# A change to a kernel

A Trainium2 kernel in raw Bass. Each change is traced through the code before it is run; then its result is given, and at the end why.

## The inputs

The reference program's inputs, by name, type and shape:

~~~text
x: float32 [16, 56, 256]
ctx_1024: float32 [16, 1500, 128]
mask_BxS2_bf1: bool [16, 1500]
L0_xattn_Wq: float32 [256, 2048]
L0_xattn_Wk: float32 [128, 1024]
L0_xattn_Wv: float32 [128, 1024]
L0_xattn_Wo: float32 [2048, 256]
L0_ffn_factors: float32 [8, 256, 256]
L0_ffn_bias: float32 [256]
L1_xattn_Wq: float32 [256, 2048]
L1_xattn_Wk: float32 [128, 2048]
L1_xattn_Wv: float32 [128, 2048]
L1_xattn_Wo: float32 [2048, 256]
L1_xattn_gq: float32 [128]
L1_xattn_gk: float32 [128]
L1_ffn_w_router: float32 [256, 16]
L1_ffn_we1: float32 [16, 256, 128]
L1_ffn_we3: float32 [16, 256, 128]
L1_ffn_we2: float32 [16, 128, 256]
L1_ffn_ws1: float32 [256, 512]
L1_ffn_ws3: float32 [256, 512]
L1_ffn_ws2: float32 [512, 256]
~~~

## The kernel

This version passes the check below. Parts that the changes do not touch are left out, as marked.

~~~python
from collections import namedtuple
from contextlib import ExitStack
import concourse.bass as bass
from concourse import mybir
F32 = mybir.dt.float32
F32R = mybir.dt.float32r
BF16 = mybir.dt.bfloat16
U8 = mybir.dt.uint8
ALU = mybir.AluOpType
ACT = mybir.ActivationFunctionType
AX = mybir.AxisListType
B, QS, D = 16, 56, 256
S, C = 1500, 128
H, HD, G0 = 16, 128, 8
KT, NT = 125, 12
QW, HALF = H * QS, H * QS // 2
TT, NTT = 112, 8
KC = D // 128
RANK, E, HS = 8, 16, 512
NEXP = E + HS // 128
# ... lines 21 to 23 left out
MASKED = 32768.0
SCALE = float(HD) ** -0.5
MC, NMC = 500, 3
QBLK = 8
NG = 4
DVE_G = 3
STEPS = ["MMMMM"] * 2 + ["MMMMMA"] * 2 + ["MMMMNNA", "NNNNNA", "NNNNNAA", "TNNNNNA"] + ["NNNNNA"] * 2 + ["NNNNNAA", "NNNNA"]
SIDE = "".join(STEPS)
NSIDE = len(SIDE)
# ... lines 33 to 39 stand in the diff
    eng.wait_ge(sem, value)
def side_number(k):
    return SIDE[:k].count(SIDE[k])
def side_done(s, batch, k):
    if SIDE[k] == "A":
        return s.side_act, SIDE_A * batch + SIDE[:k + 1].count("A")
    return s.side_dve, SIDE_V * batch + sum(x != "A" for x in SIDE[:k + 1])
def layer_norm_vector(dve, m, s):
    for j in range(NTT):
# ... lines 49 to 55 left out
    dve.reciprocal(m.rstd[:, :], m.std[:, :]).then_inc(s.ln_rstd, 1)
    dve.wait_ge(s.ln_rstd, 1)
    for j in range(NTT):
        dve.tensor_scalar(m.xn[:, j, :], m.x[:, j, :], m.meanvar[:, j, 0:1], m.rstd[:, j:j + 1],
                          ALU.subtract, ALU.mult).then_inc(s.xn, 1)
# ... lines 61 to 68 left out
class Banks:
    def __init__(self, jobs, sems, count=8):
        self.jobs, self.sems, self.count = jobs, sems, count
    def number(self, n):
        return sum(j[0] == self.jobs[n][0] for j in self.jobs[:n + 1])
    def wait_free(self, pe, n):
        if n >= self.count:
            pe.wait_ge(self.sems[self.jobs[n - self.count][0]], self.number(n - self.count))
def before_attention(nc, m, a, tag, sem):
# ... lines 78 to 80 left out
    jobs += [("dve", "gram", g) for g in range(DVE_G)]
# ... lines 82 to 85 left out
    with ExitStack() as ctx:
        sb = lambda n, sh, dt: ctx.enter_context(nc.sbuf_tensor(f"{tag}_{n}", sh, dt))
        bk = [ctx.enter_context(nc.psum_tensor(f"{tag}_bk{i}", [128, 512], F32)) for i in range(8)]
        wqT = sb("wqT", [HD, H, D], F32)
# ... lines 90 to 93 left out
        msum = sb("msum", [KT, B], F32)
        masku = sb("masku", [KT, B, NT], U8)
        maskf = sb("maskf", [KT, B, NT], F32)
        block = ctx.enter_context(nc.Block())
        @block.sync
        def _(sp):
# ... lines 100 to 107 left out
            sp.dma_start(m.row_of[:, :, :], a.row_of).then_inc(s.ld_const, 16)
            sp.dma_start(m.pick[:, :, :], a.pick).then_inc(s.ld_const, 16)
        @block.scalar
        def _(act):
            layer_norm_scalar(act, m, s)
            act.wait_ge(s.ld_w1, 32)
            act.activation(m.norm_hi[:, DVE_G * 512:], wk1[:, :], ACT.Copy).then_inc(s.w_hi, 1)
            for n, (who, kind, i) in enumerate(jobs):
# ... lines 116 to 119 left out
                elif kind == "gram":
                    act.wait_ge(s.ready, n + 1)
                    act.activation(m.norm_hi[:, 512 * i:512 * i + 512], bank[:, :], ACT.Copy).then_inc(s.g_hi, 1)
                elif kind == "turn":
                    act.wait_ge(s.ready, n + 1)
                    act.activation(m.xnT[:, i // 2, HALF * (i % 2):HALF * (i % 2) + HALF], bank[:, 0:HALF],
                                   ACT.Copy).then_inc(s.on_act, 1)
                elif who == "act":
                    act.wait_ge(s.ready, n + 1)
                    h, half = i // 2, i % 2
                    act.activation(m.qs[:, 8 * half:8 * half + 8, h, :],
                                   bank[:, 0:HALF].rearrange("p (b q) -> p b q", q=QS), ACT.Copy).then_inc(s.on_act, 1)
        @block.vector
        def _(dve):
# ... lines 134 to 139 left out
            dve.tensor_scalar(m.mask_bias[:, :, :], masku[:, :, :], MASKED, -MASKED, ALU.mult, ALU.add).then_inc(s.const, 1)
# ... lines 141 to 144 left out
            dve.tensor_tensor(m.norm_lo[:, DVE_G * 512:], wk1[:, :], m.norm_hi[:, DVE_G * 512:].bitcast(F32),
                              ALU.subtract).then_inc(s.const, 1)
            for n, (who, kind, i) in enumerate(jobs):
                bank = bk[n % 8]
                if who != "dve":
                    continue
# ... lines 151 to 156 left out
                elif kind == "valid":
                    dve.tensor_scalar(m.valid[:, :], bank[:, 0:B], 1.0, None, ALU.min).then_inc(s.on_dve, 1)
                else:
                    h, half = i // 2, i % 2
                    dve.tensor_copy(m.qs[:, 8 * half:8 * half + 8, h, :],
                                    bank[:, 0:HALF].rearrange("p (b q) -> p b q", q=QS)).then_inc(s.on_dve, 1)
        @block.tensor
        def _(pe):
            for n, (who, kind, i) in enumerate(jobs):
# ... lines 166 to 174 left out
                elif kind == "gram":
# ... lines 176 to 181 left out
                elif kind == "valid":
                    pe.wait_ge(s.mcount, 2)
                    pe.wait_ge(s.const, 1)
                    last = pe.matmul(bank[:, 0:B], m.ones[0:KT, :], msum[:, :], start=True, stop=True)
                elif kind == "turn":
# ... lines 187 to 193 left out
                else:
                    if i == 0:
                        pe.wait_ge(s.on_act, 12)
                    h, half = i // 2, i % 2
                    for kc in range(KC):
                        last = pe.matmul(bank[:, 0:HALF], fold[:, h, kc, :], m.xnT[:, kc, HALF * half:HALF * half + HALF],
                                         start=kc == 0, stop=kc == KC - 1)
                last.then_inc(s.ready, 1)
def attention(nc, m, a, tag, sem, first):
# ... lines 203 to 212 stand in the diff
        psum = lambda n, sh: ctx.enter_context(nc.psum_tensor(f"{tag}_{n}", sh, F32))
        land = sb("land", [C, S], F32)
        chi = [sb(f"chi{i}", [C, S], F32R) for i in range(2)]
        clo = [sb(f"clo{i}", [C, S], F32R) for i in range(2)]
        nat = sb("nat", [KT, NT, C], F32)
        nhi = [sb(f"nhi{i}", [KT, NT, C], F32R) for i in range(2)]
        nlo = [sb(f"nlo{i}", [KT, NT, C], F32R) for i in range(2)]
        qhi = [sb(f"qhi{i}", [C, QW], F32R) for i in range(2)]
        qlo = [sb(f"qlo{i}", [C, QW], F32R) for i in range(2)]
        P = [sb(f"probs{i}", [KT, QW], F32) for i in range(NP)]
        phi = [sb(f"phi{i}", [KT, QW], F32R) for i in range(NP)]
        plo = [sb(f"plo{i}", [KT, QW], F32R) for i in range(NP)]
        acc = sb("acc", [KT, QW], F32)
        inv = sb("inv", [QBLK, TT], F32)
        if first:
            masku = sb("masku", [TT, S], U8)
            mrow = sb("mrow", [TT, S], BF16)
            mx = sb("mx", [TT, QBLK, NMC], F32)
            negmax = sb("negmax", [TT, QBLK], F32)
# ... lines 232 to 248 stand in the diff
            else:
                eng.wait_ge(s.p_lo1, NT * b + t + 1)
        def batches(eng, body):
            body(0, 0, True, True)
            body(1, 1, True, True)
            with eng.Fori(1, B // 2 - 1) as i:
                body(2 * i, 0, True, True)
                body(2 * i + 1, 1, True, True)
            body(B - 2, 0, True, False)
            body(B - 1, 1, False, False)
# ... lines 259 to 263 left out
        def _(sp):
            def load_land(b):
                need(sp, s.ctx_lo, b)
                sp.dma_start(land[:, :], a.ctxT[:, bass.ds(b, 1), :]).then_inc(s.ld_land, 16)
            def load_nat(b, par):
                if first:
                    need(sp, s.side_dve, SIDE_V * b)
                else:
                    need(sp, s.nat_lo, b)
                sp.dma_start(nat[:, :, :], a.ctxN[bass.ds(b, 1), :, :, :]).then_inc(s.ld_nat, 16)
            def load_mask(b):
                need(sp, s.mask_row, b)
                sp.dma_start(masku[:, :], a.mask[bass.ds(b, 1), :].to_broadcast([TT, S])).then_inc(s.ld_mask, 16)
            def body(b, par, nxt, nxt2):
                if nxt:
                    load_nat(b + 1, 1 - par)
                if nxt2:
                    load_land(b + 2)
                    if first:
                        load_mask(b + 2)
            load_land(0)
            load_nat(0, 0)
            if first:
                load_mask(0)
            load_land(1)
            if first:
                load_mask(1)
            batches(sp, body)
        @block.scalar
# ... lines 293 to 299 stand in the diff
            def nat_high(b, par):
                act.wait_ge(s.ld_nat, 16 * (b + 1))
                need(act, s.pv, NT * (b - 1))
                act.activation(nhi[par][:, :, :], nat[:, :, :], ACT.Copy).then_inc(s.nat_hi, 1)
            def norms(b, par, k):
                t = side_number(k)
# ... lines 306 to 335 stand in the diff
                dst = m.qs[:, bass.ds(b, 1), :, :].rearrange("p o (a h) q -> p (o a) (h q)", a=2)
                if first:
                    act.activation(dst, psO[:, :, 0:HALF], ACT.Copy, scale=m.valid[:, bass.ds(b, 1)]).then_inc(s.o_raw, 1)
                else:
                    act.activation(dst, psO[:, :, 0:HALF], ACT.Copy).then_inc(s.o_raw, 1)
            def body(b, par, nxt, nxt2):
                for t in range(NT):
                    if t == NT - LAG and nxt2:
# ... lines 344 to 348 left out
                    if first and nxt:
                        for k in range(STEP_AT[t], STEP_AT[t + 1]):
                            if SIDE[k] == "A":
# ... lines 352 to 357 left out
            if first:
                for k in range(NSIDE):
                    if SIDE[k] == "A":
# ... lines 361 to 365 left out
        def _(pool):
            def low_parts(b, par):
                pool.wait_ge(s.ctx_hi, b + 1)
                pool.tensor_tensor(clo[par][:, :], land[:, :], chi[par][:, :].bitcast(F32), ALU.subtract).then_inc(s.ctx_lo, 1)
                if first:
                    pool.wait_ge(s.q_hi, b + 1)
                    pool.tensor_tensor(qlo[par][:, :], m.qs[:, bass.ds(b, 1), :, :].rearrange("p o h q -> p (o h q)"),
# ... lines 373 to 377 left out
            def mask_row(b):
                pool.wait_ge(s.ld_mask, 16 * (b + 1))
                if not (isinstance(b, int) and b == 0):
                    q, v = side_done(s, b - 1, SIDE.rindex("M"))
                    pool.wait_ge(q, v)
                pool.sem_inc(s.pool_passed, 1)
                pool.tensor_scalar(mrow[:, :], masku[:, :], MASKED, -MASKED, ALU.mult, ALU.add).then_inc(s.mask_row, 1)
            def prob_low(b, par, t):
                pool.wait_ge(s.p_hi, NT * b + t + 1)
# ... lines 387 to 393 stand in the diff
                else:
                    pool.wait_ge(s.acc, (NT - 1) * b + t - 1)
                    pool.tensor_tensor(acc[:, :], acc[:, :], P[t % NP][:, :], ALU.add).then_inc(s.acc, 1)
            def body(b, par, nxt, nxt2):
                for t in range(NT):
                    if POOL_LO and t % 2 == 0:
                        prob_low(b, par, t)
                    if t > 0:
# ... lines 402 to 404 left out
                    if t == 2 and nxt and first:
                        nat_low(b + 1, 1 - par)
                    if t == 8 and first and nxt2:
                        mask_row(b + 2)
            low_parts(0, 0)
            if first:
                nat_low(0, 0)
                mask_row(0)
                mask_row(1)
            batches(pool, body)
        @block.vector
        def _(dve):
            def max_chunk(b, par, k):
                i = side_number(k)
                j, c = i // NMC, i % NMC
                dve.wait_ge(s.side_pe, NSIDE * b + k + 1)
# ... lines 421 to 427 stand in the diff
                if i == QBLK * NMC - 1:
                    q, v = side_done(s, b, k)
                    dve.wait_ge(q, v)
# ... lines 431 to 438 stand in the diff
                i = side_number(k)
                t, g = i // DVE_G, i % DVE_G
                if i == 0:
                    dve.wait_ge(s.nat_lo, b + 1)
                    dve.scalar_tensor_tensor(nat[:, :, :], nat[:, :, :], 2.0, nhi[par][:, :, :].bitcast(F32),
                                             ALU.mult, ALU.subtract).then_inc(s.xq, 1)
# ... lines 445 to 451 stand in the diff
                                                    msq[:, t, 4 * g + c:4 * g + c + 1])
                last.then_inc(s.side_dve, 1)
            def side_job(b, par, k):
                {"M": max_chunk, "N": norms, "T": spread_shift}[SIDE[k]](b, par, k)
            def norms_out(b):
                dve.wait_ge(s.side_dve, SIDE_V * (b + 1))
                dve.wait_ge(s.side_act, SIDE_A * (b + 1))
                dst = m.rk[:, bass.ds(b, 1), :, :].rearrange("p o t h -> p (o t) h")
                dve.tensor_scalar(dst[:, :, 0:12], msq[:, :, :], 1.0 / HD, RMS_EPS, ALU.mult, ALU.add).then_inc(s.rk_pre, 1)
                dve.tensor_scalar(dst[:, :, 12:16], msqa[:, :, :], 1.0 / HD, RMS_EPS, ALU.mult, ALU.add).then_inc(s.rk_pre, 1)
# ... lines 462 to 468 stand in the diff
            def prob_low(b, par, t):
                dve.wait_ge(s.p_hi, NT * b + t + 1)
                dve.tensor_tensor(plo[t % NP][:, :], P[t % NP][:, :], phi[t % NP][:, :].bitcast(F32),
                                  ALU.subtract).then_inc(s.p_lo1, 1)
            def nat_low(b, par):
                dve.wait_ge(s.nat_hi, b + 1)
                dve.tensor_tensor(nlo[par][:, :, :], nat[:, :, :], nhi[par][:, :, :].bitcast(F32),
                                  ALU.subtract).then_inc(s.nat_lo, 1)
            def query_low(b, par):
# ... lines 478 to 491 stand in the diff
                    if not first:
                        for tile in ahead(b, par, t, nxt):
                            scale_scores(*tile)
# ... lines 495 to 503 stand in the diff
                        elif nxt:
                            prob_low(b + 1, 1 - par, 0)
                        if nxt and t == 3:
                            nat_low(b + 1, 1 - par)
                        if nxt and t == 6:
                            query_low(b + 1, 1 - par)
                        continue
                    jobs = [k for k in range(STEP_AT[t], STEP_AT[t + 1]) if SIDE[k] != "A" and k > 0] if nxt else []
# ... lines 512 to 517 left out
                if first and nxt:
                    norms_out(b + 1)
            if first:
                for k in range(NSIDE):
                    if SIDE[k] != "A":
                        side_job(0, 0, k)
                norms_out(0)
            else:
                nat_low(0, 0)
                query_low(0, 0)
                for t in range(LAG):
# ... lines 529 to 540 stand in the diff
                        pe.wait_ge(s.q_lo, b + 1)
# ... lines 542 to 563 stand in the diff
                    low_done(pe, b, t)
                    pe.wait_ge(s.p_hi, NT * b + t + 1)
                    if t == 0:
                        pe.wait_ge(s.nat_lo, b + 1)
                        need(pe, s.o_raw, b)
                cols = slice(HALF * half, HALF * half + HALF)
                out = psO[:, half, 0:HALF]
                pe.matmul(out, nlo[par][:, t, :], phi[t % NP][:, cols], start=t == 0, stop=False)
                pe.matmul(out, nhi[par][:, t, :], plo[t % NP][:, cols], start=False, stop=False)
# ... lines 573 to 603 stand in the diff
                                     start=True, stop=True)
                elif kind == "T":
                    pe.wait_ge(s.negmax, b + 1)
                    last = pe.transpose(bank[0:QBLK, 0:TT], negmax[:, :], m.ident[0:TT, 0:TT])
                else:
                    t, g = (i // DVE_G, i % DVE_G) if kind == "N" else (i, DVE_G)
                    keys, cols = slice(KT * t, KT * t + KT), slice(512 * g, 512 * g + 512)
                    if kind == "A":
                        if t == 0:
                            pe.wait_ge(s.ctx_lo, b + 1)
                        pe.matmul(bank[0:KT, :], clo[par][:, keys], m.norm_hi[:, cols], start=True, stop=False)
                    pe.matmul(bank[0:KT, :], chi[par][:, keys], m.norm_lo[:, cols], start=kind == "N", stop=False)
                    last = pe.matmul(bank[0:KT, :], chi[par][:, keys], m.norm_hi[:, cols], start=False, stop=True)
                last.then_inc(s.side_pe, 1)
            def body(b, par, nxt, nxt2):
                start = isinstance(b, int) and b == 0
                for t in range(NT):
                    jobs = list(range(STEP_AT[t], STEP_AT[t + 1])) if first and nxt else []
                    def side_jobs(count):
                        for k in jobs[:count]:
# ... lines 624 to 635 stand in the diff
                    values_half(b, par, t, 1)
                    side_jobs(len(jobs))
            if first:
                for k in range(NSIDE):
                    side_job(0, 0, k)
            for t in range(LAG):
# ... lines 642 to 649 stand in the diff
    s = semaphores(sem, tag, ["ld_x", "ld_wv", "ld_wo", "ld_fac", "ld_bias", "ld_wq", "ld_wk", "ld_g", "ready", "on_act", "on_dve", "fac",
                 "gain", "rk_std", "rk_inv", "q", "sq", "ms", "std", "rinv", "qn", "qf", "q_out", "bias"])
    jobs = [("act", "vo", i) for i in range(8)]
    jobs += [("act", "outT", i) for i in range(4)]
    jobs += [("dve", "out", i) for i in range(4)]
    jobs += [("act", "turn", i) for i in range(4)]
    jobs += [("dve", "ffn", j) for j in range(NTT)]
    jobs += [("act", "turn2", i) for i in range(4)]
    banks = Banks(jobs, {"act": s.on_act, "dve": s.on_dve})
    with ExitStack() as ctx:
# ... lines 660 to 662 left out
        wo = sb("wo", [HD, H, D], F32)
        vo = sb("vo", [C, H, D], F32)
        yT = m.xnT
        fac = sb("fac", [128, KC, RANK, D], F32)
        fsum = sb("fsum", [128, KC, D], F32)
        bias = sb("bias", [TT, D], F32)
# ... lines 669 to 672 left out
        sq = [sb(f"sq{i}", [HD, HALF], F32) for i in range(2)]
        std = [sb(f"std{i}", [HD, HALF], F32) for i in range(2)]
        qn = [sb(f"qn{i}", [HD, HALF], F32) for i in range(2)]
# ... lines 676 to 679 left out
        def _(sp):
# ... lines 681 to 684 left out
            sp.dma_start(bias[:, :], a.bias.to_broadcast([TT, D])).then_inc(s.ld_bias, 16)
# ... lines 686 to 689 left out
        def _(act):
            for n, (who, kind, i) in enumerate(jobs):
# ... lines 692 to 696 left out
                if who != "act":
                    continue
# ... lines 699 to 702 left out
                elif kind == "outT":
                    act.activation(yT[:, i // 2, HALF * (i % 2):HALF * (i % 2) + HALF], bank[:, 0:HALF],
                                   ACT.Copy).then_inc(s.on_act, 1)
                else:
                    act.activation(m.xnT[:, i // 2, HALF * (i % 2):HALF * (i % 2) + HALF], bank[:, 0:HALF],
                                   ACT.Copy).then_inc(s.on_act, 1)
            for n in range(NQ + 3):
                if n < NQ:
                    act.wait_ge(s.q, n + 1)
                    need(act, s.ms, n - 1)
                    act.activation(sq[n % 2][:, :], bk[n % 4][:, 0:HALF], ACT.Square).then_inc(s.sq, 1)
                if 1 <= n <= NQ:
                    act.wait_ge(s.ms, n)
                    need(act, s.rinv, n - 2)
                    act.activation(std[(n - 1) % 2][:, :], bk[4 + (n - 1) % 2][:, 0:HALF], ACT.Sqrt, bias=m.eps[:, 0:1],
                                   scale=1.0 / HD).then_inc(s.std, 1)
                if n >= 3:
                    k = n - 3
                    act.wait_ge(s.qf, k + 1)
                    act.activation(m.qs[:, 8 * (k % 2):8 * (k % 2) + 8, k // 2, :],
                                   bk[6 + k % 2][:, 0:HALF].rearrange("p (b q) -> p b q", q=QS), ACT.Copy).then_inc(s.q_out, 1)
        @block.vector
        def _(dve):
# ... lines 726 to 729 left out
            dve.tensor_scalar(gain[:, :], gains[:, 0:1], gains[:, 1:2], SCALE, ALU.mult, ALU.mult).then_inc(s.gain, 1)
            for n, (who, kind, i) in enumerate(jobs):
                bank = bk[n % 8]
                if kind == "turn" and i == 0:
# ... lines 734 to 737 left out
                    dve.tensor_tensor(m.x[:, :, :], m.x[:, :, :], bias[:, :].unsqueeze(1).to_broadcast([TT, NTT, D]),
                                      ALU.add).then_inc(s.bias, 1)
                    dve.wait_ge(s.rk_std, 1)
                    dve.reciprocal(m.rk[:, :, :, :], m.rk[:, :, :, :]).then_inc(s.rk_inv, 1)
# ... lines 742 to 744 left out
                if who != "dve":
                    continue
                dve.wait_ge(s.ready, n + 1)
                if kind == "out":
                    dve.tensor_tensor(m.x[:, 2 * i:2 * i + 2, :], bank[0:TT, :].rearrange("p (j d) -> p j d", d=D),
                                      m.x[:, 2 * i:2 * i + 2, :], ALU.add).then_inc(s.on_dve, 1)
                else:
                    if i == 0:
                        dve.wait_ge(s.bias, 1)
                    dve.scalar_tensor_tensor(m.x[:, i, :], bank[0:TT, 0:D], float(RANK) ** -0.5, m.x[:, i, :],
                                             ALU.mult, ALU.add).then_inc(s.on_dve, 1)
            dve.wait_ge(s.gain, 1)
            for n in range(NQ):
                dve.wait_ge(s.std, n + 1)
                need(dve, s.qf, n - 1)
                dve.reciprocal(qn[n % 2][:, :], std[n % 2][:, :]).then_inc(s.rinv, 1)
                dve.wait_ge(s.rinv, n + 1)
                dve.scalar_tensor_tensor(qn[n % 2][:, :], bk[n % 4][:, 0:HALF], gain[:, 0:1], qn[n % 2][:, :],
                                         ALU.mult, ALU.mult).then_inc(s.qn, 1)
        @block.tensor
        def _(pe):
            for n, (who, kind, i) in enumerate(jobs):
                bank = bk[n % 8]
                banks.wait_free(pe, n)
                if kind == "vo":
# ... lines 770 to 772 left out
                    for c in range(2):
                        last = pe.matmul(bank[:, D * c:D * c + D], wvT[:, i, :], wo[:, 2 * i + c, :], start=True, stop=True)
                elif kind == "outT":
                    if i == 0:
                        pe.wait_ge(s.on_act, 8)
                    for h in range(H):
                        last = pe.matmul(bank[:, 0:HALF], vo[:, h, 128 * (i // 2):128 * (i // 2) + 128],
                                         m.qs[:, 8 * (i % 2):8 * (i % 2) + 8, h, :], start=h == 0, stop=h == H - 1)
                elif kind == "out":
# ... lines 782 to 786 left out
                elif kind in ("turn", "turn2"):
# ... lines 788 to 793 left out
                else:
# ... lines 795 to 797 left out
                    for kc in range(KC):
                        last = pe.matmul(bank[0:TT, 0:D], m.xnT[:, kc, TT * i:TT * i + TT], fsum[:, kc, :],
# ... lines 800 to 805 left out
            for n in range(NQ + 3):
                if n < NQ:
                    need(pe, s.qn, n - 3)
                    for kc in range(KC):
                        last = pe.matmul(bk[n % 4][:, 0:HALF], wq[:, kc, HD * (n // 2):HD * (n // 2) + HD],
                                         m.xnT[:, kc, HALF * (n % 2):HALF * (n % 2) + HALF], start=kc == 0, stop=kc == KC - 1)
                    last.then_inc(s.q, 1)
                if 1 <= n <= NQ:
                    pe.wait_ge(s.sq, n)
                    need(pe, s.std, n - 2)
                    pe.matmul(bk[4 + (n - 1) % 2][:, 0:HALF], m.ones[:, :], sq[(n - 1) % 2][:, :],
                              start=True, stop=True).then_inc(s.ms, 1)
                if n >= 3:
                    k = n - 3
                    pe.wait_ge(s.qn, k + 1)
                    need(pe, s.q_out, k - 1)
                    pe.matmul(bk[6 + k % 2][:, 0:HALF], wkT[:, k // 2, :], qn[k % 2][:, :], start=True, stop=True).then_inc(s.qf, 1)
def after_attention(nc, m, a, out, tag, sem):
# ... lines 824 to 831 left out
    with ExitStack() as ctx:
# ... lines 833 to 835 left out
        wo = sb("wo", [HD, H, D], F32)
        vo = sb("vo", [C, H, D], F32)
        yT = m.xnT
        wr = sb("wr", [128, KC, E], F32)
        tri = sb("tri", [TT, E, E], F32)
        lmax = sb("lmax", [TT, NTT], F32)
        lsub = sb("lsub", [TT, NTT, E], F32)
        ex = sb("ex", [TT, NTT, E], F32)
        cmp = sb("cmp", [TT, NTT, E, E], F32)
        rank = [sb(f"rank{i}", [TT, NTT, E], F32) for i in range(2)]
        sel = sb("sel", [TT, NTT, E], F32)
# ... lines 847 to 850 left out
        we = [sb(f"we{i}", [128, 2 * KC * 128 + D], F32) for i in range(2)]
        silu = [sb(f"silu{i}", [128, HALF], F32) for i in range(2)]
# ... lines 853 to 861 left out
        def _(sp):
# ... lines 863 to 865 left out
            sp.dma_start(tri[:, :, :], a.tri.to_broadcast([TT, E, E])).then_inc(s.ld_r, 16)
            def body(e, par):
                need(sp, s.y, 4 * (e - 1))
                sp.dma_start(we[par][:, :], a.experts[bass.ds(e, 1), :, :]).then_inc((s.ld_e0, s.ld_e1)[par], 16)
# ... lines 870 to 874 left out
        def _(act):
            for n, (who, kind, i) in enumerate(jobs):
                if kind == "turn" and i == 0:
                    layer_norm_scalar(act, m, s)
                if who != "act":
                    continue
# ... lines 881 to 884 left out
                elif kind == "outT":
                    act.activation(yT[:, i // 2, HALF * (i % 2):HALF * (i % 2) + HALF], bank[:, 0:HALF],
                                   ACT.Copy).then_inc(s.on_act, 1)
                else:
                    act.activation(m.xnT[:, i // 2, HALF * (i % 2):HALF * (i % 2) + HALF], bank[:, 0:HALF],
                                   ACT.Copy).then_inc(s.on_act, 1)
            act.wait_ge(s.logit, 2)
            act.activation(ex[:, :, :], lsub[:, :, :], ACT.Exp).then_inc(s.exp, 1)
            def body(e, par):
                for half in range(2):
                    act.wait_ge(s.h1, 2 * e + half + 1)
                    need(act, s.hid, 2 * e + half - 1)
                    act.activation(silu[half][:, :], bk[half][:, 0:HALF], ACT.Silu).then_inc(s.silu, 1)
            experts(act, body)
        @block.vector
        def _(dve):
            for n, (who, kind, i) in enumerate(jobs):
# ... lines 902 to 905 left out
                if who != "dve":
                    continue
                dve.wait_ge(s.ready, n + 1)
                if kind == "out":
                    dve.tensor_tensor(m.x[:, 2 * i:2 * i + 2, :], bank[0:TT, :].rearrange("p (j d) -> p j d", d=D),
                                      m.x[:, 2 * i:2 * i + 2, :], ALU.add).then_inc(s.on_dve, 1)
                else:
                    lg = bank[0:TT, 0:NTT * E].rearrange("p (j e) -> p j e", e=E)
                    dve.tensor_reduce(lmax[:, :], lg, AX.X, ALU.max).then_inc(s.logit, 1)
                    dve.wait_ge(s.logit, 1)
                    dve.tensor_tensor(lsub[:, :, :], lg, lmax[:, :].unsqueeze(2).to_broadcast([TT, NTT, E]),
# ... lines 917 to 919 left out
            other = ex[:, :, :].unsqueeze(2).to_broadcast([TT, NTT, E, E])
            own = ex[:, :, :].unsqueeze(3).to_broadcast([TT, NTT, E, E])
# ... lines 922 to 927 left out
            dve.tensor_tensor(cmp[:, :, :, :], cmp[:, :, :, :], tri[:, :, :].unsqueeze(1).to_broadcast([TT, NTT, E, E]),
                              ALU.mult).then_inc(s.rt, 1)
# ... lines 930 to 934 left out
            dve.scalar_tensor_tensor(sel[:, :, :], rank[0][:, :, :], TOPK - 0.5, ex[:, :, :], ALU.is_lt, ALU.mult).then_inc(s.rt, 1)
# ... lines 936 to 938 left out
            dve.reciprocal(rtop[:, :], top[:, :]).then_inc(s.rt, 1)
            dve.wait_ge(s.rt, 9)
            dve.scalar_tensor_tensor(cw[:, :, 0:E], sel[:, :, :], TOPK / (TOPK + 1.0),
                                     rtop[:, :].unsqueeze(2).to_broadcast([TT, NTT, E]), ALU.mult, ALU.mult).then_inc(s.cw, 1)
            dve.memset(cw[:, :, E:NEXP], 1.0 / (TOPK + 1.0)).then_inc(s.cw, 1)
            dve.wait_ge(s.cw, 2)
            def body(e, par):
                for half in range(2):
                    dve.wait_ge(s.silu, 2 * e + half + 1)
                    dve.wait_ge(s.h3, 2 * e + half + 1)
                    need(dve, s.y, 4 * (e - 1))
                    dve.tensor_tensor(hid[par][:, HALF * half:HALF * half + HALF], bk[2 + half][:, 0:HALF], silu[half][:, :],
                                      ALU.mult).then_inc(s.hid, 1)
                need(dve, s.add, NTT * (e - 1))
                dve.tensor_copy(cwe[par][:, :], cw[:, :, bass.ds(e, 1)].rearrange("p j o -> p (j o)")).then_inc(s.cwe, 1)
                dve.wait_ge(s.cwe, e + 1)
                need(dve, s.add, NTT * e)
                for j in range(NTT):
                    dve.wait_ge(s.y, 4 * e + j // 2 + 1)
                    dve.scalar_tensor_tensor(m.x[:, j, :], bk[4 + j // 2][0:TT, D * (j % 2):D * (j % 2) + D],
                                             cwe[par][:, j:j + 1], m.x[:, j, :], ALU.mult, ALU.add).then_inc(s.add, 1)
            experts(dve, body)
        @block.tensor
        def _(pe):
            for n, (who, kind, i) in enumerate(jobs):
                bank = bk[n % 8]
                banks.wait_free(pe, n)
                if kind == "vo":
# ... lines 967 to 969 left out
                    for c in range(2):
                        last = pe.matmul(bank[:, D * c:D * c + D], wvT[:, 2 * i + c, :], wo[:, 2 * i + c, :], start=True, stop=True)
                elif kind == "outT":
                    if i == 0:
                        pe.wait_ge(s.on_act, 8)
                    for h in range(H):
                        last = pe.matmul(bank[:, 0:HALF], vo[:, h, 128 * (i // 2):128 * (i // 2) + 128],
                                         m.qs[:, 8 * (i % 2):8 * (i % 2) + 8, h, :], start=h == 0, stop=h == H - 1)
                elif kind == "out":
# ... lines 979 to 983 left out
                elif kind == "turn":
# ... lines 985 to 990 left out
                else:
                    pe.wait_ge(s.on_act, 16)
                    pe.wait_ge(s.ld_r, 32)
                    for j in range(NTT):
                        for kc in range(KC):
                            last = pe.matmul(bank[0:TT, E * j:E * j + E], m.xnT[:, kc, TT * j:TT * j + TT], wr[:, kc, :],
# ... lines 997 to 999 left out
            def body(e, par):
                pe.wait_ge((s.ld_e0, s.ld_e1)[par], 16 * (e // 2 + 1))
                w = we[par]
                for half in range(2):
                    need(pe, s.silu, 2 * e + half - 1)
                    for kc in range(KC):
                        last = pe.matmul(bk[half][:, 0:HALF], w[:, 128 * kc:128 * kc + 128],
                                         m.xnT[:, kc, HALF * half:HALF * half + HALF], start=kc == 0, stop=kc == KC - 1)
                    last.then_inc(s.h1, 1)
                    need(pe, s.hid, 2 * e + half - 1)
                    for kc in range(KC):
                        last = pe.matmul(bk[2 + half][:, 0:HALF], w[:, 256 + 128 * kc:384 + 128 * kc],
                                         m.xnT[:, kc, HALF * half:HALF * half + HALF], start=kc == 0, stop=kc == KC - 1)
                    last.then_inc(s.h3, 1)
                for j in range(NTT):
                    if j % 2 == 0:
                        pe.wait_ge(s.hid, 2 * e + (1 if j < 4 else 2))
                        need(pe, s.add, NTT * (e - 1) + j + 2)
                    last = pe.matmul(bk[4 + j // 2][0:TT, D * (j % 2):D * (j % 2) + D], hid[par][:, TT * j:TT * j + TT],
                                     w[:, 512:512 + D], start=True, stop=True)
# ... lines 1020 to 1022 left out
def build(nc, a, out):
    with ExitStack() as ctx:
# ... lines 1025 to 1027 left out
        m.qs = sb("qs", [128, B, H, QS], F32)
        m.rk = sb("rk", [KT, B, NT, H], F32)
        m.ident = sb("ident", [128, 128], F32)
        m.ones = sb("ones", [128, 128], F32)
        m.row_of = sb("row_of", [128, QBLK, QBLK], F32)
        m.pick = sb("pick", [QBLK, QBLK, 128], F32)
        m.eps = sb("eps", [128, 1], F32)
        def with_norm_buffers(run, *args):
            with ExitStack() as inner:
                add = lambda n, sh: inner.enter_context(nc.sbuf_tensor(f"{args[0]}_{n}", sh, F32))
                if run is before_attention:
                    m.x = add("x", [TT, NTT, D])
                m.xn, m.xnT = add("xn", [TT, NTT, D]), add("xnT", [128, KC, QW])
# ... lines 1041 to 1043 left out
        with ExitStack() as only:
            for_first = lambda n, sh, dt: only.enter_context(nc.sbuf_tensor(n, sh, dt))
            m.ones8 = for_first("ones8", [QBLK, KT], F32R)
            m.diag = for_first("diag", [QBLK, QW], F32)
            m.mask_bias = for_first("mask_bias", [KT, B, NT], F32)
            m.valid = for_first("valid", [128, B], F32)
# ... lines 1050 to 1053 left out
        m.x = sb("x", [TT, NTT, D], F32)
# ... lines 1055 to 1057 left out
def kernel(**inputs):
# ... lines 1059 to 1071 left out
    side = lambda w: w.reshape(-1, 2, 128, 128).transpose(0, 2, 1, 3).reshape(-1, 128, 256)
    arrays = {
# ... lines 1074 to 1080 left out
        "row_of": c(np.broadcast_to(np.eye(8, dtype=np.float32), (128, 8, 8))),
        "pick": np.repeat(np.eye(8, dtype=np.float32)[:, :, None], 128, axis=2),
# ... lines 1083 to 1086 left out
        "bias": i["L0_ffn_bias"].reshape(1, 256),
# ... lines 1088 to 1092 left out
        "experts": c(np.concatenate([side(w1), side(w3), w2], axis=2)),
# ... lines 1094 to 1102 left out
~~~

## The check

Each version is built for the chip and then run in the instruction-level simulator with its race detector on. The run must end, and the outputs must be finite and agree with the reference within bounds. A version can fail by a data race, a semaphore race, a deadlock, NaN or inf, wrong values, a read of memory that it has not written, or a refusal by the build. The simulator fills memory that was never written with NaN and refuses most reads of bytes that still belong to an earlier tile.

## Change 1, to the kernel above

~~~diff
--- before.py
+++ after.py
@@ -33,7 +33,10 @@
 STEP_AT = [sum(len(x) for x in STEPS[:t]) for t in range(NT + 1)]
 SIDE_V = sum(x != "A" for x in SIDE)
 SIDE_A = SIDE.count("A")
-assert (SIDE.count("M"), SIDE.count("N"), SIDE_A) == (QBLK * NMC, NT * DVE_G, NT) and NSIDE % 2 == 1
+ORDER = [("S", 0, 0), ("S", 0, 1), ("S", 1, 0), ("S", 1, 1), ("D", 0, 0), ("E", 0, 0), ("E", 0, 1)]
+ORDER += [("S", t, half) for t in range(2, NT) for half in range(2)]
+assert len(ORDER) % 3 == 0
+assert (SIDE.count("M"), SIDE.count("N"), SIDE_A) == (QBLK * NMC, NT * DVE_G, NT)
 def need(eng, sem, value):
     if isinstance(value, int) and value <= 0:
         return
@@ -203,10 +206,11 @@
     s = semaphores(sem, tag, [
         "ld_land", "ld_nat", "ld_mask", "ctx_hi", "ctx_lo", "q_hi", "q_lo", "nat_hi", "nat_lo", "xq", "mask_row",
         "scores", "scaled", "probs", "p_hi", "p_lo0", "p_lo1", "pv", "acc", "den", "inv", "spread", "o_raw", "o_done",
-        "side_pe", "side_dve", "side_act", "negmax", "rk_pre", "dve_passed", "pool_passed"])
-    consumed = s.probs if first else s.scaled
+        "side_pe", "side_dve", "side_act", "negmax", "rk_pre", "dve_passed", "pool_passed",
+        "act_passed"])
     LAG = 1 if first else 2
     NP = 2 if first else 3
+    PIECES = 2 if first else 1
     POOL_LO = NT // 2 if first else 0
     with ExitStack() as ctx:
         sb = lambda n, sh, dt: ctx.enter_context(nc.sbuf_tensor(f"{tag}_{n}", sh, dt))
@@ -232,17 +236,32 @@
             shift = [sb(f"shift{i}", [QBLK, QW], F32R) for i in range(2)]
             msq = sb("msq", [KT, NT, 12], F32)
             msqa = sb("msqa", [KT, NT, 4], F32)
-            side = [psum(f"side{i}", [128, 512]) for i in range(2)]
+            side = [psum(f"side{i}", [128, 512]) for i in range(3)]
+            slots = psum("slots", [128, 3, 512])
         else:
             scaled = [sb(f"scaled{i}", [KT, QW], F32) for i in range(2)]
             norm_banks = psum("norm", [128, 2, 512])
-        slots = psum("slots", [128, 2, 2, 512])
+            slots = psum("slots", [128, 2, 2, 512])
         psO = psum("psO", [128, 2, 512])
         block = ctx.enter_context(nc.Block())
-        def slot_of(par, t):
-            return (par, 1 - par)[t] if first and t < 2 else (par + 1 + t) % 2 if first else t % 2
-        def norm_slot(par):
-            return slots[:, par, :, :] if first else norm_banks[:, :, :]
+        def bank_of(kind, t, half):
+            return slots[:, ORDER.index((kind, t, half)) % 3, :]
+        def wait_bank(pe, b, kind, t, half):
+            at = ORDER.index((kind, t, half)) - 3
+            while True:
+                if at < 0:
+                    b, at = b - 1, at + len(ORDER)
+                if isinstance(b, int) and b < 0:
+                    return
+                kind, t, half = ORDER[at]
+                if kind == "S" and isinstance(b, int) and b == B:
+                    at -= 3
+                    continue
+                if kind == "S":
+                    return need(pe, s.probs, 2 * (NT * b + t) + half + 1)
+                if not (isinstance(b, int) and b == 0):
+                    return pe.wait_ge(*((s.inv, b) if kind == "D" else (s.o_done, 2 * b - 1 + half)))
+                at -= 3
         def low_done(eng, b, t):
             if POOL_LO:
                 eng.wait_ge((s.p_lo0, s.p_lo1)[t % 2], POOL_LO * b + t // 2 + 1)
@@ -293,7 +312,7 @@
         def _(act):
             def high_parts(b, par):
                 act.wait_ge(s.ld_land, 16 * (b + 1))
-                need(act, s.scores, NT * (b - 1))
+                need(act, s.scores, PIECES * NT * (b - 1))
                 act.activation(chi[par][:, :], land[:, :], ACT.Copy).then_inc(s.ctx_hi, 1)
                 act.activation(qhi[par][:, :], m.qs[:, bass.ds(b, 1), :, :].rearrange("p o h q -> p (o h q)"),
                                ACT.Copy).then_inc(s.q_hi, 1)
@@ -306,30 +325,28 @@
                 act.wait_ge(s.side_pe, NSIDE * b + k + 1)
                 if t == 0:
                     need(act, s.rk_pre, 2 * b)
-                bank = side[(k + par) % 2]
+                bank = side[k % 3]
                 for c in range(4):
                     sq = bank[0:KT, 128 * c:128 * c + 128]
                     last = act.activation(sq, sq, ACT.Square, accum_out=msqa[:, t, c:c + 1])
                 last.then_inc(s.side_act, 1)
             def exp(b, par, t):
-                if first:
-                    act.wait_ge(s.scores, NT * b + t + 1)
-                    src = slots[0:KT, slot_of(par, t), :, 0:HALF]
-                else:
-                    act.wait_ge(s.scaled, NT * b + t + 1)
-                    src = scaled[t % 2][:, :].rearrange("p (a c) -> p a c", a=2)
                 need(act, s.pv, NT * b + t + 1 - NP)
                 if t >= NP:
                     need(act, s.acc, (NT - 1) * b + max(1, t - NP))
                 else:
                     need(act, s.acc, (NT - 1) * b + t + 1 - NP)
-                dst = P[t % NP][:, :].rearrange("p (a c) -> p a c", a=2)
-                if first:
-                    bias = m.mask_bias[:, bass.ds(b, 1), t].rearrange("p o -> p o")
-                    act.activation(dst, src, ACT.Exp, bias=bias).then_inc(s.probs, 1)
-                else:
-                    act.activation(dst, src, ACT.Exp).then_inc(s.probs, 1)
-                act.wait_ge(s.probs, NT * b + t + 1)
+                for i in range(PIECES):
+                    if first:
+                        act.wait_ge(s.scores, 2 * (NT * b + t) + i + 1)
+                        act.sem_inc(s.act_passed, 1)
+                        bias = m.mask_bias[:, bass.ds(b, 1), t].rearrange("p o -> p o")
+                        act.activation(P[t % NP][:, HALF * i:HALF * i + HALF], bank_of("S", t, i)[0:KT, 0:HALF], ACT.Exp,
+                                       bias=bias).then_inc(s.probs, 1)
+                    else:
+                        act.wait_ge(s.scaled, NT * b + t + 1)
+                        act.activation(P[t % NP][:, :], scaled[t % 2][:, :], ACT.Exp).then_inc(s.probs, 1)
+                act.wait_ge(s.probs, PIECES * (NT * b + t + 1))
                 act.activation(phi[t % NP][:, :], P[t % NP][:, :], ACT.Copy).then_inc(s.p_hi, 1)
             def values_out(b):
                 act.wait_ge(s.pv, NT * b + NT)
@@ -387,7 +404,7 @@
                 pool.tensor_tensor(plo[t % NP][:, :], P[t % NP][:, :], phi[t % NP][:, :].bitcast(F32),
                                    ALU.subtract).then_inc(s.p_lo0, 1)
             def add(b, par, t):
-                pool.wait_ge(s.probs, NT * b + t + 1)
+                pool.wait_ge(s.probs, PIECES * (NT * b + t + 1))
                 if t == 1:
                     need(pool, s.den, b)
                     pool.tensor_tensor(acc[:, :], P[0][:, :], P[1][:, :], ALU.add).then_inc(s.acc, 1)
@@ -421,7 +438,7 @@
                 if i == 0:
                     dve.wait_ge(s.mask_row, b + 1)
                     need(dve, s.negmax, b)
-                bank = side[(k + par) % 2][0:TT, 0:MC]
+                bank = side[k % 3][0:TT, 0:MC]
                 dve.sem_inc(s.dve_passed, 1)
                 dve.tensor_tensor_reduce(bank, bank, mrow[:, MC * c:MC * c + MC], 1.0, -3.0e38, ALU.add, ALU.max,
                                          mx[:, j, c:c + 1]).then_inc(s.side_dve, 1)
@@ -431,8 +448,8 @@
                     dve.tensor_reduce(negmax[:, :], mx[:, :, :], AX.X, ALU.max, negate=True).then_inc(s.negmax, 1)
             def spread_shift(b, par, k):
                 dve.wait_ge(s.side_pe, NSIDE * b + k + 1)
-                need(dve, s.scores, NT * (b - 1))
-                src = side[(k + par) % 2][0:QBLK, 0:TT].unsqueeze(1).to_broadcast([QBLK, QBLK, TT])
+                need(dve, s.scores, 2 * NT * (b - 1))
+                src = side[k % 3][0:QBLK, 0:TT].unsqueeze(1).to_broadcast([QBLK, QBLK, TT])
                 dve.tensor_tensor(shift[par][:, :].rearrange("p (j c) -> p j c", c=TT), src,
                                   m.diag[:, :].rearrange("p (j c) -> p j c", c=TT), ALU.mult).then_inc(s.side_dve, 1)
             def norms(b, par, k):
@@ -445,7 +462,7 @@
                     dve.wait_ge(s.xq, b + 1)
                     need(dve, s.rk_pre, 2 * b)
                 dve.wait_ge(s.side_pe, NSIDE * b + k + 1)
-                bank = side[(k + par) % 2]
+                bank = side[k % 3]
                 for c in range(4):
                     u = bank[0:KT, 128 * c:128 * c + 128]
                     last = dve.tensor_tensor_reduce(u, u, nat[:, t, :], 1.0, 0.0, ALU.mult, ALU.add,
@@ -462,7 +479,7 @@
             def scale_scores(b, par, t):
                 dve.wait_ge(s.scores, NT * b + t + 1)
                 need(dve, s.probs, NT * b + t - 1)
-                src = slots[0:KT, slot_of(par, t), :, 0:HALF].rearrange("p a (h q) -> p a h q", q=QS)
+                src = slots[0:KT, t % 2, :, 0:HALF].rearrange("p a (h q) -> p a h q", q=QS)
                 rk = m.rk[:, bass.ds(b, 1), t, :].rearrange("p o (a h) -> p (o a) h", a=2).unsqueeze(3)
                 dve.tensor_tensor(scaled[t % 2][:, :].rearrange("p (a h q) -> p a h q", a=2, q=QS), src,
                                   rk.to_broadcast([KT, 2, H // 2, QS]), ALU.mult).then_inc(s.scaled, 1)
@@ -478,14 +495,21 @@
                 dve.wait_ge(s.q_hi, b + 1)
                 dve.tensor_tensor(qlo[par][:, :], m.qs[:, bass.ds(b, 1), :, :].rearrange("p o h q -> p (o h q)"),
                                   qhi[par][:, :].bitcast(F32), ALU.subtract).then_inc(s.q_lo, 1)
-            def invert(b, par):
+            def invert(b):
                 dve.wait_ge(s.den, b + 1)
-                dve.reciprocal(inv[:, :], norm_slot(par)[0:QBLK, 0, 0:TT]).then_inc(s.inv, 1)
-            def normalise(b, par):
-                dve.wait_ge(s.spread, b + 1)
+                src = bank_of("D", 0, 0) if first else norm_banks[:, 0, :]
+                dve.reciprocal(inv[:, :], src[0:QBLK, 0:TT]).then_inc(s.inv, 1)
+            def normalise(b):
                 dve.wait_ge(s.o_raw, b + 1)
                 o = m.qs[:, bass.ds(b, 1), :, :].rearrange("p o (a h) q -> p (o a) (h q)", a=2)
-                dve.tensor_tensor(o, norm_slot(par)[:, :, 0:HALF], o, ALU.mult).then_inc(s.o_done, 1)
+                if first:
+                    for half in range(2):
+                        dve.wait_ge(s.spread, 2 * b + half + 1)
+                        dve.tensor_tensor(o[:, half, :], bank_of("E", 0, half)[:, 0:HALF], o[:, half, :],
+                                          ALU.mult).then_inc(s.o_done, 1)
+                else:
+                    dve.wait_ge(s.spread, 2 * b + 2)
+                    dve.tensor_tensor(o, norm_banks[:, :, 0:HALF], o, ALU.mult).then_inc(s.o_done, 1)
             def body(b, par, nxt, nxt2):
                 start = isinstance(b, int) and b == 0
                 for t in range(NT):
@@ -495,9 +519,9 @@
                     if first and t == 0 and nxt:
                         side_job(b + 1, 1 - par, 0)
                     if t == 0 and not start:
-                        invert(b - 1, par)
+                        invert(b - 1)
                     if t == 1 and not start:
-                        normalise(b - 1, par)
+                        normalise(b - 1)
                     if not first:
                         if t < NT - 1:
                             prob_low(b, par, t + 1)
@@ -529,12 +553,11 @@
                     scale_scores(0, 0, t)
                 prob_low(0, 0, 0)
             batches(dve, body)
-            invert(B - 1, 0)
-            normalise(B - 1, 0)
+            invert(B - 1)
+            normalise(B - 1)
         @block.tensor
         def _(pe):
             def scores_half(b, par, t, half):
-                slot = slot_of(par, t)
                 if half == 0:
                     if t == 0:
                         pe.wait_ge(s.ctx_lo, b + 1)
@@ -542,22 +565,18 @@
                         if first:
                             pe.wait_ge(*side_done(s, b, SIDE.index("T")))
                     if not first:
-                        need(pe, consumed, NT * b + t - 1)
-                    elif t < 3:
-                        need(pe, consumed, NT * b + (t - 1 if t != 2 else 2))
-                    elif t == 3:
-                        need(pe, s.o_done, b)
-                    else:
-                        pe.wait_ge(consumed, NT * b + t - 1)
+                        need(pe, s.scaled, NT * b + t - 1)
+                if first:
+                    wait_bank(pe, b, "S", t, half)
                 keys = slice(KT * t, KT * t + KT)
                 cols = slice(HALF * half, HALF * half + HALF)
-                out = slots[0:KT, slot, half, 0:HALF]
+                out = (bank_of("S", t, half) if first else slots[:, t % 2, half, :])[0:KT, 0:HALF]
                 pe.matmul(out, clo[par][:, keys], qhi[par][:, cols], start=True, stop=False)
                 pe.matmul(out, chi[par][:, keys], qlo[par][:, cols], start=False, stop=False)
                 last = pe.matmul(out, chi[par][:, keys], qhi[par][:, cols], start=False, stop=not first)
                 if first:
                     last = pe.matmul(out, m.ones8[:, :], shift[par][:, cols], start=False, stop=True)
-                if half == 1:
+                if first or half == 1:
                     last.then_inc(s.scores, 1)
             def values_half(b, par, t, half):
                 if half == 0:
@@ -573,31 +592,38 @@
                 last = pe.matmul(out, nhi[par][:, t, :], phi[t % NP][:, cols], start=False, stop=t == NT - 1)
                 if half == 1:
                     last.then_inc(s.pv, 1)
-            def sums(b, par):
+            def sums(b):
                 pe.wait_ge(s.acc, (NT - 1) * (b + 1))
                 if first:
-                    pe.wait_ge(consumed, NT * B if isinstance(b, int) and b == B - 1 else NT * (b + 1) + 1)
-                need(pe, s.o_done, b)
+                    wait_bank(pe, b + 1, "D", 0, 0)
+                    out = bank_of("D", 0, 0)
+                else:
+                    need(pe, s.o_done, b)
+                    out = norm_banks[:, 0, :]
                 for j in range(QBLK):
-                    last = pe.matmul(norm_slot(par)[0:QBLK, 0, 0:TT], m.row_of[0:KT, j, :], acc[:, TT * j:TT * j + TT],
+                    last = pe.matmul(out[0:QBLK, 0:TT], m.row_of[0:KT, j, :], acc[:, TT * j:TT * j + TT],
                                      start=j == 0, stop=j == QBLK - 1)
                 last.then_inc(s.den, 1)
-            def spread(b, par):
+            def spread(b):
                 pe.wait_ge(s.inv, b + 1)
-                for j in range(QBLK):
-                    last = pe.matmul(norm_slot(par)[:, j // 4, TT * (j % 4):TT * (j % 4) + TT], m.pick[:, j, :], inv[:, :],
-                                     start=True, stop=True)
-                last.then_inc(s.spread, 1)
+                for half in range(2):
+                    if first:
+                        wait_bank(pe, b + 1, "E", 0, half)
+                    out = bank_of("E", 0, half) if first else norm_banks[:, half, :]
+                    for j in range(4):
+                        last = pe.matmul(out[:, TT * j:TT * j + TT], m.pick[:, 4 * half + j, :], inv[:, :],
+                                         start=True, stop=True)
+                    last.then_inc(s.spread, 1)
             def side_job(b, par, k):
                 kind, i = SIDE[k], side_number(k)
-                bank = side[(k + par) % 2]
+                bank = side[k % 3]
                 if k == 0:
                     pe.wait_ge(s.ctx_hi, b + 1)
                     pe.wait_ge(s.q_hi, b + 1)
-                if k >= 2:
-                    pe.wait_ge(*side_done(s, b, k - 2))
+                if k >= 3:
+                    pe.wait_ge(*side_done(s, b, k - 3))
                 elif not (isinstance(b, int) and b == 0):
-                    pe.wait_ge(*side_done(s, b - 1, k - 2 + NSIDE))
+                    pe.wait_ge(*side_done(s, b - 1, max(j for j in range(NSIDE) if j % 3 == k)))
                 if kind == "M":
                     j, c = i // NMC, i % NMC
                     last = pe.matmul(bank[0:TT, 0:MC], qhi[par][:, TT * j:TT * j + TT], chi[par][:, MC * c:MC * c + MC],
@@ -624,12 +650,12 @@
                             side_job(b + 1, 1 - par, k)
                         del jobs[:count]
                     if t == 1 and not start:
-                        spread(b - 1, par)
+                        spread(b - 1)
                     for half in range(2):
                         for tile in ahead(b, par, t, nxt):
                             scores_half(*tile, half)
                         if half == 1 and t == 0 and not start:
-                            sums(b - 1, par)
+                            sums(b - 1)
                         side_jobs(len(jobs) // (4 - half))
                     values_half(b, par, t, 0)
                     side_jobs(len(jobs) // 2)
@@ -642,8 +668,8 @@
                 for half in range(2):
                     scores_half(0, 0, t, half)
             batches(pe, body)
-            sums(B - 1, 0)
-            spread(B - 1, 0)
+            sums(B - 1)
+            spread(B - 1)
 def between_layers(nc, m, a, tag, sem):
     s1 = semaphores(sem, tag + "1", LN_SEMAPHORES)
     s2 = semaphores(sem, tag + "2", LN_SEMAPHORES)
~~~

### Trace

1. The hunks, in order.
- Constants: `ORDER` is added, and the odd-`NSIDE` assert is dropped.
- Semaphores: `act_passed` is new, `consumed` goes, and `PIECES` is 2 when `first`, else 1.
- PSUM: three `side` banks, and `slots` becomes `[128, 3, 512]` for the first layer. The other layer keeps `[128, 2, 2, 512]` plus `norm_banks`.
- `bank_of` and `wait_bank` replace `slot_of` and `norm_slot`.
- ACT: the `scores` threshold in `high_parts` is rescaled, `norms` uses `side[k % 3]`, and `exp` runs per half in the first layer.
- Pool: the `probs` threshold in `add` is rescaled.
- DVE: `side[k % 3]`, the `scores` threshold in `spread_shift`, and `invert`/`normalise` change; `o_done` counts two per batch in the first layer.
- PE: `scores` counts two per tile in the first layer, `spread` counts two per batch, and side jobs wait on `k - 3`.

2. PSUM space. First layer: `side` 3, `slots` 3, `psO` 2, which is 8 banks. Other layer: `norm` 2, `slots` 4, `psO` 2, also 8. The Trainium skill (PSUM) gives 8 banks of 2 KiB per partition, so both fit exactly. SBUF does not grow.

3. `ORDER` against PE issue order. The indices are S00=0, S01=1, S10=2, S11=3, D=4, E0=5, E1=6, then S(t,h)=7+2(t-2)+h, ending with S(11,1)=26. That is 27 entries, and 27 % 3 = 0, so banks continue across batches. With `LAG = 1`, S00 and S01 of batch b are issued in `body(b-1)` at t=11 (in the prologue for b=0). In `body(b)`, t=0 issues S10, S11, then `sums(b - 1)`; t=1 issues `spread(b - 1)`, then S20, S21. The definition of `ahead` is left out, but the prologue and the old slots fit this reading. The list matches the issue order, with D and E belonging to the previous batch.

4. Does `wait_bank` name the true previous occupant?
- S00: 0-3 goes to 24 of b-1, S(10,1), threshold 2(12(b-1)+10)+2. Bank 0 both times.
- S01 reaches 25, and S10 reaches 26.
- S11 waits for S00, D for S01, E0 for S10, E1 for S11.
- S20 finds D: `(s.inv, b)`, and `invert(b-1)` makes the count b.
- S21 finds E0: `2 * b - 1 + half` = 2b-1, the first `o_done` of `normalise(b-1)`. S30 finds E1: 2b.
- A middle tile S(6,0) has index 15 and waits on index 12, S(4,1), by `probs`.

Every reuse therefore follows the consumer's completion increment.

5. The ends. For b=0, S20 finds D, takes `at -= 3`, and reaches S01 with threshold 2; S21 and S30 step to S10 and S11. S00, S01 and S10 reach b=-1 and return. `sums(15)` calls with b=16: index 1 is S with `b == B`, so it steps to 25 of batch 15, bank 1, which is D's bank. E0 goes 2, -1, to 26, bank 2. E1 goes 3, 0, -3, to 24, bank 0. All three are the last occupants. For a loop register the `isinstance` tests are false and the ordinary thresholds apply.

6. Can the new waits close a cycle? S(t+1,1) waits for `probs` of (t,0). That `exp` needs `pv` up to t-2, `acc`, and scores of t, all issued by PE before body step t reaches this wait. S01 of b+1, at t=11, waits for `exp(b,11)` half 0; `pv` count 12b+10 was issued at t=9. A side norms from step 10 may precede it on ACT, and their PE jobs end with step 10. The placement of `exp` in the ACT body is left out; side norms visibly follow that gap.

7. S11 of b waits for `exp(b,0)`, which needs `pv` 12b-1 and `acc` 11b-1, both from batch b-1. `sums(b-1)` then needs `acc` 11b, whose last add reads P of (b-1,11). The add that needs `den` b is `add(b,1)`, and only `exp(b,2)` waits for it. No loop through `sums`.

8. `spread(b-1)` now waits for `exp(b,1)`. Its scores were issued at t=0, and it needs `pv` 12b and `acc` 11b. DVE reaches `normalise(b-1)` after its step-0 side jobs; PE issues these by the end of t=0. S21 then waits for the first `o_done`, which needs only E0 (already issued) and `o_raw`. This closes.

9. Side banks. The lengths 5,5,6,6,7,6,7,7,6,6,7,5 total 73. Previous batch: k=72 is bank 0, 70 is bank 1, 71 is bank 2. `max(j for j in range(NSIDE) if j % 3 == k)` gives 72, 70, 71 for k=0, 1, 2. Within a batch k-3 is the last user. Thus no parity term is needed. k=72 is "A", so the wait is `side_act`; ACT does that job at t=11 of the preceding body, after its PE job. `side_done` counts on one engine's in-order counter. Consumers all index `k % 3`: `max_chunk`, `spread_shift`, both `norms`.

10. Rescaled counts. `scores` rises 24 per batch in the first layer, so `PIECES * NT * (b - 1)` and `2 * NT * (b - 1)` still mean every score of b-2. `probs` rises 24, and `phi` waits for `PIECES * (NT * b + t + 1)`, covering both halves before reading P; Pool `add` uses the same count. In the other layer `scores` rises once, at `half == 1`, and `scale_scores` keeps `NT * b + t + 1`. Its `spread` rises twice and `normalise` waits for 2b+2; `o_done` rises once and `sums` waits for b. Consistent.

11. Overwrites of SBUF. `exp` still waits for `pv` and `acc` before the first half writes P. For t=2, `acc` 11b+1 means `add(b,1)` has read P[0] and P[1]. `inv` is rewritten by `invert(b)` after `normalise(b-1)` waited on both spreads. `shift[par]` waits as before. Each `normalise` half writes a disjoint part of `m.qs`.

12. Collisions and legality. D, E and S halves sit in whole separate banks; ACT reads one while PE writes another, and step 4 orders each reuse, as the Trainium skill (PSUM) requires by bank and quadrant. Operand shapes: `bank_of(...)[0:KT, 0:HALF]` is 125 by 448, matching P's half; `o[:, half, :]` is 128 by 448, matching four 112-column matmuls. The four `spread` matmuls each use `start=True` and do not accumulate, so clearing the bank's bits loses no data. `sums` has no other matmul in its bank during its eight.

13. `act.sem_inc(s.act_passed, 1)` has no waiter, like the existing `dve_passed`, so no printed wait can be met by it. The semaphore total cannot be formed, since some lists are left out; one more for each layer's `attention` is a small addition.

14. Weighing. No fault was found. The riskiest access is E0/E1 and D sharing the rotating score banks. It is closed by `return pe.wait_ge(*((s.inv, b) if kind == "D" else (s.o_done, 2 * b - 1 + half)))` before the next score write, and by the `probs` waits before D and E. The residue is the unseen ACT body order and the semaphore total. The forecast is that the version passes.

Verdict before the run: it passes the check (chance of passing: 86 in 100).

### Result

The version passed the check.

## Why change 1 passed

A near version deadlocked:

~~~text
DeadlockException: Deadlock detected!
simulate(): machine quiescent with 38 timeline(s) still parked — deadlock:
  The program has branches, so an instruction said to be still to come may never run.
  Core 0: PE is stuck at I-7898 (Matmult, kernel.py:601): l0_probs (Sem133) is 384 and must be >= 386. Everything found on this core that adds 
~~~

From that version to this one:

~~~diff
--- before.py
+++ after.py
@@ -255,4 +255,7 @@
                     return
                 kind, t, half = ORDER[at]
+                if kind == "S" and isinstance(b, int) and b == B:
+                    at -= 3
+                    continue
                 if kind == "S":
                     return need(pe, s.probs, 2 * (NT * b + t) + half + 1)
~~~

The place most likely to break was the tail, where `sums(B - 1)` and `spread(B - 1)` call `wait_bank` with b = 16, a batch whose scores are never issued.

`ORDER` puts D at 4, so its walk lands on index 1, `("S", 0, 1)` of batch 16. The added test `if kind == "S" and isinstance(b, int) and b == B:` steps three further back. That gives index 25 of batch 15, `("S", 11, 0)`, the last real occupant of that bank. E0 ends at 26 and E1, after two skips, at 24.

The near version lacks those three lines. There D takes `2 * (NT * b + t) + half + 1` with b = 16, t = 0, half = 1, which is 386. The run's `probs` total is 2 * 12 * 16 = 384. The message says exactly this: `l0_probs (Sem133) is 384 and must be >= 386`, with PE stuck at a Matmult, likely the first of `sums(B - 1)`.

The rule comes from the code: a wait may name only an increment that some instruction makes. Inside the loop every named predecessor exists, and each bank reuse waits for its reader, as the skill's PSUM page asks by bank and quadrant.

The trace in hindsight. The forecast was right. Step 5 decided it: it walked b = 16 for D, E0 and E1 and reached indices 25, 26 and 24, which recount correctly.

Step 7 has one false detail: "only `exp(b,2)` waits for it". With `max(1, t - NP)`, `exp(b,3)` also asks for 11b+1, and Pool's add at t = 2 waits for the same count. `exp(b,2)` is merely the first waiter on ACT, so the conclusion stands. Step 6 also counts `acc` among what is "all issued by PE"; Pool's `add` raises it, from `probs` of earlier tiles and, for `add(b,1)`, after `den` b, whose `sums(b - 1)` PE issues at t=0, so no cycle follows from that either.

Step 3 guessed at `ahead`. Steps 6 and 9 rested on left-out lines of the ACT body, and step 13 left the semaphore total open. The pass settles the deadlock and build doubts for the simulator; a chip was not run.

To carry over. When a rotating-bank wait is computed from a fixed order list, evaluate it for the calls after the last batch and compare each threshold with the semaphore's final total.
